# A change to a kernel

A Trainium2 kernel in raw Bass. Each change is traced through the code before it is run; then its result is given, and at the end why.

## The kernel

This version passes the check below. Parts that the changes do not touch are left out, as marked.

~~~python
from contextlib import ExitStack
import numpy as np
import concourse.bass as bass
from concourse import mybir
ALU = mybir.AluOpType
ACT = mybir.ActivationFunctionType
AX = mybir.AxisListType
F32 = mybir.dt.float32
BF16 = mybir.dt.bfloat16
I32 = mybir.dt.int32
U32 = mybir.dt.uint32
P = 128
N = 6250
D = 256
# ... lines 15 to 17 left out
KC = D // P
NB = (N + P - 1) // P
LAST = N - (NB - 1) * P
# ... lines 21 to 38 left out
EPS = 1e-5
SLOPE = 0.2
IN_RANGE = "the tables are made on the chip, every entry is a count bounded by the shapes"
MH = 64
NE = 8
# ... lines 44 to 46 left out
F1 = 1024
CAP = -(-5 * N // (4 * NE))
CT = (CAP + P - 1) // P
FMAX = 3.4028234e38
RW = 2 * D + 2
# ... lines 52 to 56 left out
        self.eng, self.sem, self.base, self.n, self.first = eng, sem, 0, 0, 0
    def did(self, ins):
        ins.then_inc(self.sem, 1)
        self.n += 1
    def sync(self):
        self.eng.wait_ge(self.sem, self.base + self.n)
# ... lines 63 to 65 left out
        self.base, self.n = self.first + k * self.per, 0
    def end(self, steps):
        assert self.n == self.per, (self.n, self.per)
        self.base, self.n = self.first + steps * self.per, 0
# ... lines 70 to 77 left out
    last = min(n for _, _, n in stages) // unroll
# ... lines 79 to 89 left out
def at_least(k, n):
    return not isinstance(k, int) or k >= n
class Chip:
    pass
def end_stage(nc, m):
    nc.clear_and_free_semaphores(m.live)
    m.live.clear()
    nc.all_engine_barrier()
def edge_steps(nc, m, a):
    with ExitStack() as ctx:
        def sb(name, shape, dt=F32):
            return ctx.enter_context(nc.sbuf_tensor("es_" + name, shape, dt))
# ... lines 102 to 111 left out
        ones = sb("ones", [1, P])
# ... lines 113 to 134 left out
        bank = [ps(f"bank{i}") for i in range(4)]
# ... lines 136 to 142 left out
        turned, turnedback, chain = m.sem("es_turned"), m.sem("es_turnedback"), m.sem("es_chain")
# ... lines 144 to 348 left out
    def sb(name, shape):
        return ctx.enter_context(nc.sbuf_tensor("pn_" + name, shape, F32))
# ... lines 351 to 364 left out
        def sb(name, shape, dt=F32):
            return ctx.enter_context(nc.sbuf_tensor("pn_" + name, shape, dt))
# ... lines 367 to 369 left out
        st = m.st
# ... lines 371 to 375 left out
        xt = sb("xt", [P, 2, D])
        xls = sb("xls", [P, 2, LW])
        bank = [ctx.enter_context(nc.psum_tensor(f"pn_bank{i}", [P, 512], F32)) for i in range(8)]
# ... lines 379 to 439 left out
                def normalise(k, u, r):
                    if at_least(k, 2):
                        dve.wait_ge(s["gram_made"], k - 1)
                    xk = x[:, k, :] if isinstance(k, int) else x[:, bass.ds(k, 1), :].rearrange("p a d -> p (a d)")
                    nc.vector.tensor_scalar(xn[:, u, 0:D], xk, m.mean[:, bass.ds(k, 1)], m.rstd[:, bass.ds(k, 1)],
                                            ALU.subtract, ALU.mult).then_inc(s["xn_ready"], 1)
# ... lines 446 to 459 left out
            def _(act):
                finish_stats(None, act, 1, nc, m, st, None, s["var"], s["std"])
                def evacuate(k, u, r):
                    act.wait_ge(s["xt_made"], k + 1)
                    if at_least(k, 2):
                        act.wait_ge(s["xr_made"], k - 1)
                        act.wait_ge(xt_stored[u], 16 * r)
                    nc.scalar.copy(xt[:, u, :], xt_ps[u][:, 0:D]).then_inc(s["xt_ready"], 1)
                pipeline(act, NB, 2, (0, evacuate))
# ... lines 469 to 481 left out
                def turn(k, u, r):
                    pe.wait_ge(s["xn_ready"], k + 1)
                    if at_least(k, 2):
                        pe.wait_ge(s["xt_ready"], k - 1)
                    for q in range(KC):
                        last = nc.tensor.transpose(xt_ps[u][:, q * P:(q + 1) * P], xn[:, u, q * P:(q + 1) * P], m.ident[:, :])
                    last.then_inc(s["xt_made"], 1)
# ... lines 489 to 508 left out
        def sb(name, shape, dt=F32):
            return ctx.enter_context(nc.sbuf_tensor("se_" + name, shape, dt))
        def ps(name, shape, dt=F32):
# ... lines 512 to 516 left out
        dlb, place = sb("dlb", [P, 2, GS * P], BF16), sb("place", [P, 1])
# ... lines 518 to 527 left out
        table = m.xl_d.rearrange("b p d -> (b p) d")
# ... lines 529 to 631 left out
def normalise_edges(nc, m, a):
    with ExitStack() as ctx:
        def sb(name, shape, dt=F32):
            return ctx.enter_context(nc.sbuf_tensor("ne_" + name, shape, dt))
# ... lines 636 to 639 left out
        bank = [ctx.enter_context(nc.psum_tensor(f"ne_bank{i}", [P, 512], F32)) for i in range(4)]
# ... lines 641 to 649 left out
            def _(pool):
                nc.gpsimd.memset(blank[:, :, 0:RW - 1], 0.0).then_inc(s["blank"], 1)
                nc.gpsimd.memset(blank[:, :, RW - 1:RW], 1.0e6).then_inc(s["blank"], 1)
# ... lines 653 to 741 left out
            def _(act):
                act.wait_ge(s["w"], 1)
                nc.scalar.activation(lnw[:, :], lnw[:, :], ACT.Ln).then_inc(s["ln"], 1)
                for q in range(4):
                    act.wait_ge(s["exps"], q + 1)
                    o = slice(q * CL // 4, (q + 1) * CL // 4)
                    nc.scalar.activation(al[:, o], al[:, o], ACT.Exp).then_inc(s["exped"], 1)
# ... lines 749 to 772 left out
def aggregate_edges(nc, m, a):
    with ExitStack() as ctx:
        def sb(name, shape, dt=F32):
            return ctx.enter_context(nc.sbuf_tensor("ae_" + name, shape, dt))
        v = sb("v", [P, 4, GS, AW])
        oh = sb("oh", [P, 2, GS, P])
        bank = [ctx.enter_context(nc.psum_tensor(f"ae_bank{i}", [P, 512], F32)) for i in range(8)]
        acc = m.big1[:, 0:NB * AW].rearrange("p (b d) -> p b d", d=AW)
        m.acc = acc
# ... lines 782 to 784 left out
        LOW = 1
# ... lines 786 to 818 left out
            def _(pool):
                def scale_high(g, w, r):
                    pool.wait_ge(landed[w], 32 * (r + 1))
                    x, ex = scaled(w, g, LOW, GS)
                    nc.gpsimd.tensor_tensor(x, x, ex, ALU.mult).then_inc(s["high_ready"], 1)
                pipeline(pool, NG, U, (0, scale_high))
# ... lines 825 to 864 left out
def of_block(t, k):
    return t[:, bass.ds(k, 1), :].rearrange("p a d -> p (a d)")
def expert_weights0(nc, m, ctx):
    FC = F0 // P
# ... lines 869 to 873 left out
    m.b2_0 = ctx.enter_context(nc.sbuf_tensor("b2_0", [P, NE, D], F32))
# ... lines 875 to 885 left out
def finish_attention(nc, m, a):
    with ExitStack() as ctx:
        def sb(name, shape, dt=F32):
            return ctx.enter_context(nc.sbuf_tensor("fa_" + name, shape, dt))
# ... lines 890 to 898 left out
        xs, xt = sb("xs", [P, 4, D]), sb("xt", [P, 4, D])
        xb, ga = sb("xb", [P, 2, D]), sb("ga", [P, 2, D])
        bank = [ctx.enter_context(nc.psum_tensor(f"fa_bank{i}", [P, 512], F32)) for i in range(6)]
# ... lines 902 to 990 left out
                def finish(k, u, r):
                    dve.wait_ge(s["gb_ready"], k + 1)
                    dve.wait_ge(s["mixed"], k + 1)
                    V.tensor_tensor(m.acc[:, bass.ds(k, 1), 0:D].rearrange("p a d -> p (a d)"), ga[:, u % 2, :], bank[u % 2][:, 0:D],
                                    ALU.add).then_inc(s["res_ready"], 1)
                def stats(k, u, r):
                    dve.wait_ge(s["res_ready"], k + 1)
                    V.bn_stats(of_block(m.st, k), m.acc[:, bass.ds(k, 1), 0:D].rearrange("p a d -> p (a d)")).then_inc(s["stat"], 1)
                pipeline(dve, NB, 4, (2, stats), (1, finish), (0, combine), (0, add))
            @block.scalar
            def _(act):
                act.wait_ge(s["sqrt_in"], 1)
                nc.scalar.activation(m.tmp1[:, :], m.tmp0[:, :], ACT.Sqrt).then_inc(s["sqrt"], 1)
# ... lines 1004 to 1047 left out
    e8 = m.e8[:, :].unsqueeze(1).to_broadcast([P, NB, NE])
# ... lines 1049 to 1058 left out
def route(nc, m, a, layer):
    with ExitStack() as ctx:
        def sb(name, shape, dt=F32):
            return ctx.enter_context(nc.sbuf_tensor(f"r{layer}_" + name, shape, dt))
        wg, bg = sb("wg", [P, KC, NE]), sb("bg", [P, NE])
        xn, xt = sb("xn", [P, 4, D]), sb("xt", [P, 4, D])
        score = sb("score", [P, NB, NE])
        mask1, mask2, both = sb("mask1", [P, NB, NE]), sb("mask2", [P, NB, NE]), sb("both", [P, NB, NE])
        tot, incl, notfirst = sb("tot", [P, NE, NB]), sb("incl", [P, NE, NB]), m.notfirst
        cand = m.w[:, 0:NB * NE].rearrange("p (b e) -> p b e", e=NE)
        slot = m.w[:, NB * NE:2 * NB * NE].rearrange("p (b e) -> p b e", e=NE)
        valid, best, tri = sb("valid", [P, NB]), sb("best", [P, NB]), sb("tri", [P, P])
        base, tiles, tint = sb("base", [P, NE]), sb("tiles", [P, NE]), sb("tint", [P, NE], I32)
        sf = sb("sf", [P, 2, NB])
        disp = sb("disp", [P, 2, 7, TW if layer == 0 else RW])
        first = sb("first", [P, NB])
        token = sb("token", [P, NB])
        didx = sb("didx", [P, 2, 2, 7], U32)
        bank = [ctx.enter_context(nc.psum_tensor(f"r{layer}_bank{i}", [P, 512], F32)) for i in range(8)]
        s = {n: m.sem(f"r{layer}_" + n) for n in ("weights masks var std xn_ready xt_made xt_ready g_made g_back counted "
                                                  "totals chain l_in exped slots d_ready r_ready t_ready indexed issued sent0 sent1 experts res_out").split()}
        sent = [s["sent0"], s["sent1"]]
        buf = (m.buf0_d, m.buf1_d)[layer]
        res = m.acc
        pairs = 2 - layer
        def rows_of(k):
            return res[:, bass.ds(k, 1), 0:D].rearrange("p a d -> p (a d)")
# ... lines 1086 to 1142 left out
                def normalise(k, u, r):
                    if at_least(k, 4):
                        dve.wait_ge(s["xt_made"], k - 3)
                    V.tensor_scalar(xn[:, u, :], rows_of(k), m.mean[:, bass.ds(k, 1)], m.rstd[:, bass.ds(k, 1)],
                                    ALU.subtract, ALU.mult).then_inc(s["xn_ready"], 1)
                def gate(k, u, r):
                    dve.wait_ge(s["g_made"], k + 1)
                    V.tensor_tensor(of_block(score, k), bank[4 + u % 2][:, 0:NE], bg[:, :], ALU.add).then_inc(s["g_back"], 1)
# ... lines 1151 to 1172 left out
                    V.tensor_tensor(both[:, :, :], mask1[:, :, :], mask2[:, :, :], ALU.add).then_inc(s["counted"], 1)
                else:
                    V.tensor_copy(both[:, :, :], mask1[:, :, :]).then_inc(s["counted"], 1)
# ... lines 1176 to 1241 left out
                            V.tensor_copy(disp[:, v // 7, :, at], what[:, bass.ds(g * 7, 7)]).then_inc(s["t_ready"], 1)
# ... lines 1243 to 1254 left out
                def evacuate(k, u, r):
                    act.wait_ge(s["xt_made"], k + 1)
                    if at_least(k, 4):
                        act.wait_ge(s["g_made"], k - 3)
                    nc.scalar.copy(xt[:, u, :], bank[u][:, 0:D]).then_inc(s["xt_ready"], 1)
# ... lines 1260 to 1263 left out
                    def residual(k, v, r):
                        if v % 7 == 0 and at_least(k, 14):
                            act.wait_ge(sent[v // 7], 16 * 7 * r)
                        nc.scalar.copy(disp[:, v // 7, v % 7, D:2 * D], rows_of(k)).then_inc(s["r_ready"], 1)
# ... lines 1268 to 1271 left out
                def turn(k, u, r):
                    pe.wait_ge(s["xn_ready"], k + 1)
                    if at_least(k, 4):
                        pe.wait_ge(s["xt_ready"], k - 3)
                    for q in range(KC):
                        last = nc.tensor.transpose(bank[u][:, q * P:(q + 1) * P], xn[:, u, q * P:(q + 1) * P], m.ident[:, :])
                    last.then_inc(s["xt_made"], 1)
# ... lines 1279 to 1292 left out
                nc.tensor.matmul(bank[7][:, 0:NB * NE], m.ones[:, :], flat, start=True, stop=True).then_inc(s["totals"], 1)
def experts0(nc, m, a):
    with ExitStack() as ctx:
        def sb(name, shape, dt=F32):
            return ctx.enter_context(nc.sbuf_tensor("e0_" + name, shape, dt))
        FC = F0 // P
        w1, b1, w2, b2 = m.w1_0, m.b1_0, m.w2_0, m.b2_0
        xs, xt = sb("xs", [P, 2, TW]), sb("xt", [P, 2, D])
        which, idx = sb("which", [P, T0]), sb("idx", [P, T0], U32)
        hb, hg, ht = sb("hb", [P, F0]), sb("hg", [P, F0]), sb("ht", [P, 2, F0])
        y = sb("y", [P, 2, D])
        bank = [ctx.enter_context(nc.psum_tensor(f"e0_bank{i}", [P, 512], F32)) for i in range(8)]
# ... lines 1305 to 1308 left out
        with nc.Block() as block:
            @block.sync
            def _(sp):
                def load(j, u, r):
                    if at_least(j, 2):
                        sp.wait_ge(s["xt_made"], j - 1)
                        sp.wait_ge(s["indexed"], j - 1)
                    sp.dma_start(xs[:, u, :], m.buf0_d[bass.ds(j * P, P), :]).then_inc(x_in[u], 16)
                pipeline(sp, T0, 2, (0, load))
            @block.vector
            def _(dve):
# ... lines 1320 to 1335 left out
                def turned(j, u, r):
                    dve.wait_ge(s["ht_made"], j + 1)
                    if at_least(j, 2):
                        dve.wait_ge(s["y_made"], j - 1)
                    V.tensor_copy(ht[:, u, :], ht_ps[u][:, :]).then_inc(s["ht_ready"], 1)
# ... lines 1341 to 1351 left out
            def _(pool):
                for j in range(T0):
# ... lines 1354 to 1356 left out
                    nc.gpsimd.indirect_dma_start(m.y0_d, bass.IndirectOffsetOnAxis(ap=idx[:, j:j + 1], axis=0), y[:, j % 2, :], None,
                                                 bounds_check=2 * NP - 1, oob_is_err=False).then_inc(y_out[j % 2], 16)
# ... lines 1359 to 1361 left out
            def _(act):
                def evacuate(j, u, r):
                    act.wait_ge(s["xt_made"], j + 1)
                    if at_least(j, 2):
                        act.wait_ge(s["h_made"], j - 1)
                    nc.scalar.copy(xt[:, u, :], xt_ps[u][:, 0:D]).then_inc(s["xt_ready"], 1)
# ... lines 1368 to 1374 left out
            def _(pe):
                def turn(j, u, r):
                    pe.wait_ge(x_in[u], 16 * (r + 1))
                    if at_least(j, 2):
                        pe.wait_ge(s["xt_ready"], j - 1)
                    for c in range(KC):
                        last = nc.tensor.transpose(xt_ps[u][:, c * P:(c + 1) * P], xs[:, u, c * P:(c + 1) * P], m.ident[:, :])
                    last.then_inc(s["xt_made"], 1)
# ... lines 1383 to 1414 left out
def combine_and_project(nc, m, a):
    with ExitStack() as ctx:
        def sb(name, shape, dt=F32):
            return ctx.enter_context(nc.sbuf_tensor("cp_" + name, shape, dt))
        G = 7
        NGR = NB // G
        y = sb("y", [P, 2, 2, G, D])
        w1 = sb("w1", [P, KC, MH])
        xn, xt = sb("xn", [P, G, D]), sb("xt", [P, G, D])
        bank = [ctx.enter_context(nc.psum_tensor(f"cp_bank{i}", [P, 512], F32)) for i in range(6)]
# ... lines 1425 to 1429 left out
        with nc.Block() as block:
# ... lines 1431 to 1449 left out
            def _(dve):
# ... lines 1451 to 1453 left out
                def combine(g, u, r):
                    dve.wait_ge(y_in[u], 32 * (r + 1))
                    c.at(g)
                    y0, res = y[:, u, 0, :, :], m.acc[:, bass.ds(g * G, G), 0:D]
# ... lines 1458 to 1465 left out
                    st = m.st[:, bass.ds(g * G, G), :]
                    mean, rstd, tmp0, tmp1 = (group(t, g) for t in (m.mean, m.rstd, m.tmp0, m.tmp1))
# ... lines 1468 to 1476 left out
                    V.tensor_scalar(tmp0, tmp0, 1.0 / D, EPS, ALU.mult, ALU.add).then_inc(s["var"], 1)
# ... lines 1478 to 1486 left out
                def scale(g, u, r):
                    for i in range(G):
                        k = g * G + i
                        dve.wait_ge(s["h_made"], k + 1)
                        V.tensor_scalar(of_block(m.table, k), bank[4 + i % 2][:, 0:MH], m.dinv[:, bass.ds(k, 1)], None,
                                        ALU.mult).then_inc(s["t_ready"], 1)
                pipeline(dve, NGR, 2, (0, combine), (0, scale))
            @block.scalar
            def _(act):
                def finish(g, u, r):
# ... lines 1497 to 1508 left out
            def _(pe):
                def turn(g, i):
# ... lines 1511 to 1517 left out
                def project(g, i):
# ... lines 1519 to 1536 left out
def convolve(nc, m, a, which):
    with ExitStack() as ctx:
        def sb(name, shape, dt=F32):
            return ctx.enter_context(nc.sbuf_tensor(f"v{which}_" + name, shape, dt))
# ... lines 1541 to 1543 left out
        xt = sb("xt", [P, D])
        bank = [ctx.enter_context(nc.psum_tensor(f"v{which}_bank{i}", [P, 512], F32)) for i in range(8)]
        s = {n: m.sem(f"v{which}_" + n) for n in "in0 in1 tiles_in oh_ready summed added started xt_in weights".split()}
        landed = [s["in0"], s["in1"]]
        iota = bank[3 + which][:, 0:P]
        table = m.t_d.rearrange("b p n -> (b p) n")
        if which == 0:
# ... lines 1551 to 1553 left out
            var, std, rstd = sb("var", [P, 2, H]), sb("std", [P, 2, H]), sb("rstd", [P, 2, H])
# ... lines 1555 to 1559 left out
        else:
            w2, b2 = sb("w2", [P, KC, D]), sb("b2", [P, D])
            ht, xb = sb("ht", [P, KC, P]), sb("xb", [P, D])
            wqt, w1 = sb("wqt", [P, KC, D]), sb("w1", [P, KC, D])
            bq, b1 = sb("bq", [P, KC]), sb("b1", [P, KC])
# ... lines 1565 to 1571 left out
        with nc.Block() as block:
# ... lines 1573 to 1624 left out
            def _(dve):
# ... lines 1626 to 1655 left out
                def variance(k, u, r):
                    dve.wait_ge(s["squared"], k + 1)
                    V.tensor_reduce(var[:, :, :], sq[:, :, :, :], AX.X, ALU.add).then_inc(s["summed16"], 1)
                    dve.wait_ge(s["summed16"], k + 1)
                    if at_least(k, 1):
                        dve.wait_ge(s["std_ready"], k)
                    V.tensor_scalar(var[:, :, :], var[:, :, :], 1.0 / HC, EPS, ALU.mult, ALU.add).then_inc(s["var_ready"], 1)
                def scale(k, u, r):
# ... lines 1664 to 1669 left out
                    wide = rstd[:, :, :].unsqueeze(3).to_broadcast([P, 2, H, HC])
# ... lines 1671 to 1682 left out
                def normalise(k, u, r):
# ... lines 1684 to 1689 left out
                def finish(k, u, r):
# ... lines 1691 to 1694 left out
                    res = of_block(m.acc, k)[:, 0:D]
                    V.tensor_tensor(res, res, xb[:, :], ALU.add).then_inc(s["res_ready"], 1)
                def refresh():
                    dve.wait_ge(s["added"], NS)
                    part = lambda t, c: t[:, 7 * c:7 * c + 7, :]
                    dinv = lambda c: m.dinv[:, 7 * c:7 * c + 7].unsqueeze(2).to_broadcast([P, 7, MH])
# ... lines 1701 to 1712 left out
                def fold():
                    c = Chain(dve, s["chain"])
                    wide = lambda row: row[:, :].unsqueeze(1).to_broadcast([P, P // HC, HC])
# ... lines 1716 to 1745 left out
            def _(act):
# ... lines 1747 to 1763 left out
                if which == 0:
                    pipeline(act, NB, 1, (1, root), (0, square))
                    act.wait_ge(s["kv_used"], NB)
                    for q in range(KC):
                        nc.scalar.copy(m.gram[:, q, 0:P + 1], bank[4 + q][:, 0:P + 1]).then_inc(s["sums_out"], 1)
                        nc.scalar.copy(m.gram[:, q, P + 1:2 * P + 1], bank[6 + q][:, 0:P]).then_inc(s["sums_out"], 1)
# ... lines 1770 to 1774 left out
            def _(pe):
                def total(g, u):
# ... lines 1777 to 1780 left out
                    at = slots_of(nc, m, mybir.EngineType.PE, g * GS, GS)
# ... lines 1782 to 1786 left out
                def project(k, u, r):
# ... lines 1788 to 1824 left out
                else:
# ... lines 1826 to 1833 left out
                                             start=(h == 0), stop=(h == KC - 1))
                    for q in range(KC):
                        for h in range(KC):
                            last = nc.tensor.matmul(bank[7][:, q:q + 1], kvw[:, h, q * P:(q + 1) * P], bq[:, h:h + 1],
                                                    start=(h == 0), stop=(h == KC - 1))
                    last.then_inc(s["m2_made"], 1)
# ... lines 1840 to 1900 stand in the diff
    eng.dma_start(w2[:, u, :, :], a["L1_ffn_w2"][bass.ds(e, 1)].rearrange("a (f p) d -> p (a f) d", p=P)).then_inc(loaded, 16)
def experts1(nc, m, a):
    with ExitStack() as ctx:
        def sb(name, shape, dt=F32):
            return ctx.enter_context(nc.sbuf_tensor("e1_" + name, shape, dt))
        FC, UT = F1 // P, CT // 2
        UR = UT * P
        used = (UR, CAP - UR)
        NU = 2 * NE
# ... lines 1910 to 1916 stand in the diff
        consts, bad = sb("consts", [P, 3]), sb("bad", [P, 3, UT, D], mybir.dt.uint8)
        bank = [ctx.enter_context(nc.psum_tensor(f"e1_bank{i}", [P, 512], F32)) for i in range(8)]
        xt_ps, h_ps, y_ps = bank[0:2], bank[2:5], bank[5:8]
        s = {n: m.sem("e1_" + n) for n in ("biases w0 w1 x0 x1 x2 x3 y0 y1 xt_made xt_ready h_made h_ready down "
                                           "y_made y_ready indexed finished issued chain").split()}
        w_in, y_out = [s["w0"], s["w1"]], [s["y0"], s["y1"]]
        x_in = [s[f"x{u}"] for u in range(4)]
        with nc.Block() as block:
            @block.sync
            def _(sp):
                sp.dma_start(b1[:, :, :], a["L1_ffn_b1"].rearrange("e (f p) -> p e f", p=P), allow_slow_non_contiguous=True)\
                    .then_inc(s["biases"], 16)
                sp.dma_start(b2[:, :, :].rearrange("p e f -> p (e f)"), a["L1_ffn_b2"].rearrange("e f -> (e f)").partition_broadcast(P))\
                    .then_inc(s["biases"], 16)
                def load(j, v, r):
                    if at_least(j, 4):
                        sp.wait_ge(s["finished"], j - 3)
                    sp.dma_start(xs[v], m.buf1_d[bass.ds(j * UR, UR), :].rearrange("(t p) d -> p t d", p=P)).then_inc(x_in[v], 16)
# ... lines 1935 to 1940 left out
            def _(pool):
                def scatter(j, v, r):
# ... lines 1943 to 1947 left out
                    for t in range(UT):
                        nc.gpsimd.indirect_dma_start(m.out, bass.IndirectOffsetOnAxis(ap=idx[:, u, t:t + 1], axis=0),
                                                     y[:, u, t, :], None, bounds_check=N - 1, oob_is_err=False).then_inc(y_out[u], 16)
                pipeline(pool, NU, 4, (0, scatter))
                for u in range(2):
                    pool.wait_ge(y_out[u], 16 * UT * NU // 2)
            @block.vector
            def _(dve):
                V = nc.vector
                def turned(j, v, r):
                    dve.wait_ge(s["xt_made"], j + 1)
# ... lines 1959 to 1964 left out
                    for q in range(KC):
                        V.tensor_copy(xt[:, q, :], xt_ps[q][:, :]).then_inc(s["xt_ready"], 1)
                def finish(j, v, r):
                    e, u = 2 * r + v // 2, v % 2
                    if at_least(j, 2):
                        dve.wait_ge(y_out[u], 16 * UT * (2 * r + v // 2))
                    for t in range(UT):
                        dve.wait_ge(s["y_made"], UT * j + t + 1)
                        V.tensor_tensor(y[:, u, t, :], y_ps[(UT * v + t) % 2][:, 0:D], of_block(b2, e), ALU.add).then_inc(s["y_ready"], 1)
                    V.tensor_copy(idx[:, u, :], xs[v][:, :, RW - 1]).then_inc(s["indexed"], 1)
                    dve.wait_ge(s["y_ready"], UT * (j + 1))
# ... lines 1976 to 2007 left out
            def _(pe):
                def turn(j, v, r):
                    pe.wait_ge(x_in[v], 16 * (r + 1))
                    if at_least(j, 1):
                        pe.wait_ge(s["xt_ready"], KC * j)
# ... lines 2013 to 2015 left out
                    last.then_inc(s["xt_made"], 1)
                def up(j, v, r):
# ... lines 2018 to 2020 left out
                    pe.wait_ge(s["xt_ready"], KC * (j + 1))
# ... lines 2022 to 2028 left out
                def down(j, v, r):
                    u = v // 2
                    pe.wait_ge(s["h_ready"], FC * (j + 1))
                    for t in range(UT):
                        if t >= 2 or at_least(j, 1):
                            pe.wait_ge(s["y_ready"], UT * j + t - 1)
# ... lines 2035 to 2038 left out
                    nc.tensor.transpose(xt_ps[0][0:1, 0:P], m.ident[:, 0:1], m.ident[:, :]).then_inc(s["down"], 1)
                pipeline(pe, NU, 4, (1, up), (0, turn), (1, down))
def memory(nc, ctx):
    m = Chip()
    def sb(name, shape, dt=F32):
        return ctx.enter_context(nc.sbuf_tensor(name, shape, dt))
    def dram(name, shape, dt=F32):
        return nc.dram_tensor(name, shape, dt).ap()
    m.live = []
    def sem(name):
        m.live.append(nc.alloc_semaphore(name=name))
        return m.live[-1]
    m.sem = sem
# ... lines 2052 to 2055 left out
    m.ident, m.iota, m.ones = sb("ident", [P, P]), sb("iota", [P, P]), sb("ones", [P, P])
# ... lines 2057 to 2065 left out
    m.buf1_d = dram("buf1_d", [NE * CT * P, RW])
    m.dinv, m.prob, m.st, m.e8 = sb("dinv", [P, NB]), sb("prob", [P, NB]), sb("st", [P, NB, 6]), sb("e8", [P, NE])
    m.slots, m.erow, m.etab = sb("slots", [P, 2, NB], U32), sb("erow", [P, T0]), sb("etab", [1, T0], I32)
    m.xj_d = dram("xj_d", [2 * NG, P, GS // 2 * LW])
    m.ex = sb("ex", [P, NS * H])
    m.mean, m.rstd = sb("mean", [P, NB]), sb("rstd", [P, NB])
    m.tmp0, m.tmp1 = sb("tmp0", [P, NB]), sb("tmp1", [P, NB])
    m.kvt, m.bd = sb("kvt", [P, KC, P]), sb("bd", [P, KC, P])
    gram = sb("gram", [P, KC * (D + 1)])
    m.gram = gram[:, :].rearrange("p (c n) -> p c n", c=KC)
    m.notfirst = gram[:, 0:NE * NB].rearrange("p (e b) -> p e b", e=NE)
# ... lines 2077 to 2084 stand in the diff
        m = memory(nc, ctx)
        m.out = out
        with ExitStack() as proj:
            projection_weights(nc, m, proj)
            edge_steps(nc, m, a)
            end_stage(nc, m)
            project_nodes(nc, m, a)
            end_stage(nc, m)
        for stage in (score_edges, normalise_edges, aggregate_edges, finish_attention):
            stage(nc, m, a)
            end_stage(nc, m)
        with ExitStack() as ffn:
            expert_weights0(nc, m, ffn)
            route(nc, m, a, 0)
            end_stage(nc, m)
            experts0(nc, m, a)
            end_stage(nc, m)
        combine_and_project(nc, m, a)
        end_stage(nc, m)
# ... lines 2104 to 2112 stand in the diff
def laid_out(inputs):
    arrays = {n: np.ascontiguousarray(v) for n, v in inputs.items() if n not in ("L0_mix_Wk", "L0_mix_Wv", "L0_mix_Wfc")}
    for name, turned in TURNED.items():
        arrays[turned] = np.ascontiguousarray(np.asarray(inputs[name]).T)
    qkv = np.asarray(inputs["L1_mix_w_qkv"]).reshape(D, H, 3 * HC)
    arrays["WqT1"] = np.ascontiguousarray(qkv[:, :, 0:HC].reshape(D, D).T)
    return arrays
def kernel(**inputs):
# ... lines 2121 to 2124 left out
    a = {n: nc.dram_tensor("in_" + n, v.shape, mybir.dt.from_np(v.dtype), kind="ExternalInput").ap() for n, v in arrays.items()}
# ... lines 2126 to 2129 left out
~~~

## The check

Each version is built for the chip and then run in the instruction-level simulator with its race detector on. The run must end, and the outputs must be finite and agree with the reference within bounds. A version can fail by a data race, a semaphore race, a deadlock, NaN or inf, wrong values, a read of memory that it has not written, or a refusal by the build. The simulator fills memory that was never written with NaN and refuses most reads of bytes that still belong to an earlier tile. The race detector takes semaphore waits and drains, with what follows from them, as order. Queue order serves between TensorE's matmuls and transposes, except in the row-tile case below; on another engine it does not order a compute instruction's write after an earlier compute instruction's read, whatever the distance. It also counts as data races, when nothing orders them, two engines on one PSUM bank and 32-partition quadrant, reads included; two matmuls from different row tiles of one tiling mode into one bank and quadrant; and two Pool instructions in which different Q7 cores both read or both write the same 16 partitions, the cores being counted from each operand's start partition. A wait on an engine's compute instruction covers its earlier compute instructions. Most reads of SBUF or PSUM bytes last written under another tensor's name are refused, padding included.

## Change 1, to the kernel above

~~~diff
--- before.py
+++ after.py
@@ -1840,61 +1840,282 @@
                     pe.wait_ge(s["folded"], 2)
                     pe.wait_ge(s["weights"], 32)
                     pipeline(pe, NR, 1, even, (1, down, NB), (0, up, NB), odd)
-def finish_convolution(nc, m, a):
+def finish_and_route1(nc, m, a):
     with ExitStack() as ctx:
         def sb(name, shape, dt=F32):
-            return ctx.enter_context(nc.sbuf_tensor("fc_" + name, shape, dt))
+            return ctx.enter_context(nc.sbuf_tensor("fr_" + name, shape, dt))
+        G = 7
+        NGR = NB // G
         w2, ut, us = sb("w2", [MH + 1, D]), sb("ut", [MH + 1, 4, P]), sb("us", [P, 4, MH])
-        bank = [ctx.enter_context(nc.psum_tensor(f"fc_bank{i}", [P, 512], F32)) for i in range(6)]
-        s = {n: m.sem("fc_" + n) for n in "weights ones u_ready ut_made ut_ready made res_ready stat".split()}
+        wg, bg = sb("wg", [P, KC, NE]), sb("bg", [P, NE])
+        xt, disp = sb("xt", [P, 4, D]), sb("disp", [P, 2, G, RW])
+        score, mask, cand, gap = (sb(n, [P, G, NE]) for n in ("score", "mask", "cand", "gap"))
+        best, least, sf = sb("best", [P, G]), sb("least", [P, G]), sb("sf", [P, G])
+        tot, incl = sb("tot", [P, NE, G]), sb("incl", [P, 2, NE, G])
+        notfirst, start, limit = sb("notfirst", [P, NE, G]), sb("start", [P, NE]), sb("limit", [P, NE])
+        valid, absent = sb("valid", [P, NB]), sb("absent", [P, NB])
+        token, tri = sb("token", [P, NB]), sb("tri", [P, P])
+        bank = [ctx.enter_context(nc.psum_tensor(f"fr_bank{i}", [P, 512], F32)) for i in range(8)]
+        s = {n: m.sem("fr_" + n) for n in ("weights masks ones u_ready ut_made ut_ready made res_ready stat chain var std xn_ready "
+                                           "xt_made xt_ready g_made g_back l_in exped counted totals t_ready p_ready r_ready slots "
+                                           "sent0 sent1 experts res_out").split()}
+        sent = [s["sent0"], s["sent1"]]
+        def rows_of(k):
+            return m.acc[:, k, 0:D]
+        def gates(g):
+            return bank[6][:, 64 * (g % 2):64 * (g % 2) + G * NE].rearrange("p (b e) -> p b e", e=NE)
+        def ranks(g):
+            return bank[7][:, 128 * (g % 2):128 * (g % 2) + G * NE]
+        def totals(g):
+            return bank[7][:, 128 * (g % 2) + 64:128 * (g % 2) + 64 + G * NE]
         with nc.Block() as block:
             @block.sync
             def _(sp):
                 sp.dma_start(w2[0:MH, :], a["L1_gnn_W2"]).then_inc(s["weights"], 16)
                 sp.dma_start(w2[MH:MH + 1, :], a["L1_gnn_b2"].rearrange("(a n) -> a n", a=1)).then_inc(s["weights"], 16)
+                sp.dma_start(wg[:, :, :], a["L1_ffn_gate_w"].rearrange("(c p) n -> p c n", p=P)).then_inc(s["weights"], 16)
+                sp.dma_start(bg[:, :], a["L1_ffn_gate_b"].partition_broadcast(P)).then_inc(s["weights"], 16)
+                for g in range(NGR):
+                    b0, b1 = G * g, min(G * g + G, NB - 1)
+                    sp.wait_ge(s["res_ready"], G * (g + 1))
+                    sp.dma_start(m.out[b0 * P:b1 * P, :].rearrange("(b p) d -> p b d", p=P), m.acc[:, b0:b1, 0:D]).then_inc(s["res_out"], 16)
+                sp.dma_start(m.out[(NB - 1) * P:N, :], m.acc[0:LAST, NB - 1, 0:D]).then_inc(s["res_out"], 16)
+                sp.wait_ge(s["res_out"], 16 * (NGR + 1))
+            @block.gpsimd
+            def _(pool):
+                nc.gpsimd.memset(tri[:, :], 1.0).then_inc(s["masks"], 1)
+                nc.gpsimd.memset(valid[:, :], 1.0).then_inc(s["masks"], 1)
+                nc.gpsimd.memset(notfirst[:, :, :], 1.0).then_inc(s["masks"], 1)
+                nc.gpsimd.iota(m.e8[:, :], [[1, NE]], base=-NE, channel_multiplier=0,
+                               allow_small_or_imprecise_dtypes=True).then_inc(s["masks"], 1)
+                nc.gpsimd.iota(token[:, :], [[P, NB]], base=0, channel_multiplier=1,
+                               allow_small_or_imprecise_dtypes=True).then_inc(s["masks"], 1)
+                nc.gpsimd.iota(start[:, :], [[CT * P, NE]], base=0, channel_multiplier=0,
+                               allow_small_or_imprecise_dtypes=True).then_inc(s["masks"], 1)
+                nc.gpsimd.iota(limit[:, :], [[CT * P, NE]], base=CAP, channel_multiplier=0,
+                               allow_small_or_imprecise_dtypes=True).then_inc(s["masks"], 1)
+                pool.wait_ge(s["masks"], 7)
+                nc.gpsimd.affine_select(out=tri[:, :], in_=tri[:, :], compare_op=ALU.is_ge, fill=0.0, base=-1,
+                                        pattern=[[1, P]], channel_multiplier=-1).then_inc(s["masks"], 1)
+                nc.gpsimd.affine_select(out=valid[:, :], in_=valid[:, :], compare_op=ALU.is_ge, fill=0.0, base=N - 1,
+                                        pattern=[[-P, NB]], channel_multiplier=-1).then_inc(s["masks"], 1)
+                nc.gpsimd.affine_select(out=notfirst[:, :, :], in_=notfirst[:, :, :], compare_op=ALU.is_ge, fill=0.0, base=-1,
+                                        pattern=[[0, NE], [1, G]], channel_multiplier=0).then_inc(s["masks"], 1)
+                for g in range(NGR):
+                    pool.wait_ge(s["r_ready"], G * (g + 1))
+                    pool.wait_ge(s["t_ready"], g + 1)
+                    pool.wait_ge(s["p_ready"], g + 1)
+                    pool.wait_ge(s["slots"], g + 1)
+                    for i in range(G):
+                        k = G * g + i
+                        nc.gpsimd.indirect_dma_start(m.buf1_d, bass.IndirectOffsetOnAxis(ap=m.slots[:, 0, k:k + 1], axis=0),
+                                                     disp[:, g % 2, i, :], None, bounds_check=m.buf1_d.shape[0] - 1,
+                                                     oob_is_err=False).then_inc(sent[g % 2], 16)
+                for u in range(2):
+                    pool.wait_ge(sent[u], 16 * G * ((NGR + 1 - u) // 2))
             @block.vector
             def _(dve):
+                c = Chain(dve, s["chain"])
                 V = nc.vector
                 V.memset(ut[MH:MH + 1, :, :], 1.0).then_inc(s["ones"], 1)
-                def scale(k, u, r):
-                    if at_least(k, 4):
+                def scale(k):
+                    if k >= 4:
                         dve.wait_ge(s["ut_made"], k - 3)
-                    V.tensor_scalar(us[:, u, :], of_block(m.agg, k), m.dinv[:, bass.ds(k, 1)], None, ALU.mult).then_inc(s["u_ready"], 1)
-                def finish(k, u, r):
+                    V.tensor_scalar(us[:, k % 4, :], m.agg[:, k, :], m.dinv[:, k:k + 1], None, ALU.mult).then_inc(s["u_ready"], 1)
+                def finish(k):
                     dve.wait_ge(s["made"], k + 1)
-                    res = of_block(m.acc, k)[:, 0:D]
-                    V.scalar_tensor_tensor(res, bank[4 + u % 2][:, 0:D], 0.0, res, ALU.max, ALU.add).then_inc(s["res_ready"], 1)
-                def stats(k, u, r):
+                    V.scalar_tensor_tensor(rows_of(k), bank[2 + k % 2][:, 0:D], 0.0, rows_of(k), ALU.max, ALU.add).then_inc(s["res_ready"], 1)
+                def stats(k):
                     dve.wait_ge(s["res_ready"], k + 1)
-                    V.bn_stats(of_block(m.st, k), of_block(m.acc, k)[:, 0:D]).then_inc(s["stat"], 1)
-                pipeline(dve, NB, 4, (0, scale), (5, finish), (6, stats))
+                    V.bn_stats(m.st[:, k, :], rows_of(k)).then_inc(s["stat"], 1)
+                def variance(g):
+                    part = slice(G * g, G * g + G)
+                    st, mean, tmp0, tmp1 = m.st[:, part, :], m.mean[:, part], m.tmp0[:, part], m.tmp1[:, part]
+                    dve.wait_ge(s["stat"], G * (g + 1))
+                    c.did(V.tensor_tensor(tmp0, st[:, :, 1], st[:, :, 4], ALU.subtract))
+                    c.did(V.tensor_tensor(tmp1, st[:, :, 2], st[:, :, 5], ALU.add))
+                    c.did(V.tensor_tensor(mean, st[:, :, 1], st[:, :, 4], ALU.add))
+                    c.sync()
+                    c.did(V.tensor_tensor(tmp0, tmp0, tmp0, ALU.mult))
+                    c.did(V.tensor_scalar(mean, mean, 0.5, None, ALU.mult))
+                    c.sync()
+                    c.did(V.scalar_tensor_tensor(tmp0, tmp0, D / 4.0, tmp1, ALU.mult, ALU.add))
+                    c.sync()
+                    V.tensor_scalar(tmp0, tmp0, 1.0 / D, EPS, ALU.mult, ALU.add).then_inc(s["var"], 1)
+                def normalise(g):
+                    part = slice(G * g, G * g + G)
+                    dve.wait_ge(s["std"], g + 1)
+                    c.did(V.reciprocal(m.rstd[:, part], m.tmp1[:, part]))
+                    if g >= 2:
+                        dve.wait_ge(sent[g % 2], 16 * G * (g // 2))
+                    V.tensor_copy(disp[:, g % 2, :, RW - 1], token[:, part]).then_inc(s["t_ready"], 1)
+                    c.sync()
+                    for i in range(G):
+                        k = G * g + i
+                        V.tensor_scalar(disp[:, g % 2, i, 0:D], rows_of(k), m.mean[:, k:k + 1], m.rstd[:, k:k + 1],
+                                        ALU.subtract, ALU.mult).then_inc(s["xn_ready"], 1)
+                def choose(g):
+                    part = slice(G * g, G * g + G)
+                    wide = lambda t: t[:, :].unsqueeze(2).to_broadcast([P, G, NE])
+                    e8 = m.e8[:, :].unsqueeze(1).to_broadcast([P, G, NE])
+                    dve.wait_ge(s["g_made"], G * (g + 1))
+                    V.tensor_tensor(score[:, :, :], gates(g), bg[:, :].unsqueeze(1).to_broadcast([P, G, NE]), ALU.add).then_inc(s["g_back"], 1)
+                    dve.wait_ge(s["g_back"], g + 1)
+                    c.did(V.tensor_reduce(best[:, :], score[:, :, :], AX.X, ALU.max))
+                    c.sync()
+                    c.did(V.tensor_tensor(cand[:, :, :], score[:, :, :], wide(best), ALU.is_equal))
+                    V.tensor_tensor(gap[:, :, :], score[:, :, :], wide(best), ALU.subtract).then_inc(s["l_in"], 1)
+                    c.sync()
+                    c.did(V.tensor_tensor(cand[:, :, :], cand[:, :, :], e8, ALU.mult))
+                    c.sync()
+                    c.did(V.tensor_reduce(least[:, :], cand[:, :, :], AX.X, ALU.min))
+                    c.sync()
+                    c.did(V.tensor_tensor(mask[:, :, :], e8, wide(least), ALU.is_equal))
+                    c.sync()
+                    V.tensor_tensor(mask[:, :, :], mask[:, :, :], valid[:, part].unsqueeze(2).to_broadcast([P, G, NE]), ALU.mult)\
+                        .then_inc(s["counted"], 1)
+                def place(g):
+                    part = slice(G * g, G * g + G)
+                    now = incl[:, g % 2, :, :]
+                    flat = lambda t: t.rearrange("p e b -> p (e b)")
+                    over, slot = score, cand
+                    dve.wait_ge(s["totals"], g + 1)
+                    c.did(V.tensor_copy(tot[:, :, :], totals(g).rearrange("p (b e) -> p e b", e=NE)))
+                    c.sync()
+                    c.did(V.tensor_tensor(tot[:, :, 0], tot[:, :, 0], start[:, :] if g == 0 else incl[:, (g - 1) % 2, :, G - 1], ALU.add))
+                    c.sync()
+                    c.did(V.tensor_tensor_scan(flat(now), flat(notfirst[:, :, :]), flat(tot[:, :, :]), 0.0, ALU.mult, ALU.add))
+                    c.sync()
+                    c.did(V.tensor_tensor(slot[:, :, :], now.rearrange("p e b -> p b e"), totals(g).rearrange("p (b e) -> p b e", e=NE), ALU.subtract))
+                    c.sync()
+                    c.did(V.tensor_tensor(slot[:, :, :], slot[:, :, :], ranks(g).rearrange("p (b e) -> p b e", e=NE), ALU.add))
+                    c.sync()
+                    c.did(V.tensor_tensor(over[:, :, :], slot[:, :, :], limit[:, :].unsqueeze(1).to_broadcast([P, G, NE]), ALU.is_ge))
+                    c.sync()
+                    c.did(V.scalar_tensor_tensor(slot[:, :, :], over[:, :, :], 1.0e6, slot[:, :, :], ALU.mult, ALU.add))
+                    c.sync()
+                    c.did(V.tensor_tensor(slot[:, :, :], mask[:, :, :], slot[:, :, :], ALU.mult))
+                    c.sync()
+                    c.did(V.tensor_reduce(sf[:, :], slot[:, :, :], AX.X, ALU.add))
+                    dve.wait_ge(s["exped"], g + 1)
+                    c.did(V.tensor_reduce(best[:, :], gap[:, :, :], AX.X, ALU.add))
+                    c.sync()
+                    c.did(V.reciprocal(m.prob[:, part], best[:, :]))
+                    V.tensor_tensor(m.slots[:, 0, part], sf[:, :], absent[:, part], ALU.add).then_inc(s["slots"], 1)
+                    c.sync()
+                    V.tensor_copy(disp[:, g % 2, :, RW - 2], m.prob[:, part]).then_inc(s["p_ready"], 1)
+                for k in range(5):
+                    scale(k)
+                dve.wait_ge(s["masks"], 10)
+                c.did(V.tensor_scalar(absent[:, :], valid[:, :], -1.0, -1.0e6, ALU.add, ALU.mult))
+                for g in range(NGR + 1):
+                    if g < NGR:
+                        for k in range(G * g, G * g + G):
+                            if k + 5 < NB:
+                                scale(k + 5)
+                            finish(k)
+                            if k > G * g:
+                                stats(k - 1)
+                        stats(G * g + G - 1)
+                        variance(g)
+                    if g >= 1:
+                        choose(g - 1)
+                    if g < NGR:
+                        normalise(g)
+                    if g >= 1:
+                        place(g - 1)
             @block.scalar
             def _(act):
-                def evacuate(k, u, r):
+                for e in range(2):
+                    load_expert_weights1(act, m, a, e, e, s["experts"])
+                def turned(k):
                     act.wait_ge(s["ut_made"], k + 1)
-                    if at_least(k, 4):
+                    if k >= 4:
                         act.wait_ge(s["made"], k - 3)
-                    nc.scalar.copy(ut[0:MH, u, :], bank[u][0:MH, 0:P]).then_inc(s["ut_ready"], 1)
-                pipeline(act, NB, 4, (0, evacuate))
+                    nc.scalar.copy(ut[0:MH, k % 4, :], bank[k % 2][0:MH, 0:P]).then_inc(s["ut_ready"], 1)
+                def normal_turned(k):
+                    act.wait_ge(s["xt_made"], k + 1)
+                    if k >= 4:
+                        act.wait_ge(s["g_made"], k - 3)
+                    nc.scalar.copy(xt[:, k % 4, :], bank[4 + k % 2][:, 0:D]).then_inc(s["xt_ready"], 1)
+                def residual(k):
+                    g = k // G
+                    if g >= 2 and k % G == 0:
+                        act.wait_ge(sent[g % 2], 16 * G * (g // 2))
+                    act.wait_ge(s["res_ready"], k + 1)
+                    nc.scalar.copy(disp[:, g % 2, k % G, D:2 * D], rows_of(k)).then_inc(s["r_ready"], 1)
+                for k in range(4):
+                    turned(k)
+                for g in range(NGR + 1):
+                    for k in range(G * g, G * g + G):
+                        if k + 4 < NB:
+                            turned(k + 4)
+                        if g >= 1:
+                            normal_turned(k - G)
+                            residual(k - G)
+                    if g < NGR:
+                        act.wait_ge(s["var"], g + 1)
+                        nc.scalar.activation(m.tmp1[:, G * g:G * g + G], m.tmp0[:, G * g:G * g + G], ACT.Sqrt).then_inc(s["std"], 1)
+                    if g >= 1:
+                        act.wait_ge(s["l_in"], g)
+                        nc.scalar.activation(gap[:, :, :], gap[:, :, :], ACT.Exp).then_inc(s["exped"], 1)
+                act.wait_ge(s["experts"], 64)
             @block.tensor
             def _(pe):
-                def turn(k, u, r):
-                    if at_least(k, 4):
-                        pe.wait_ge(s["ut_ready"], k - 3)
+                def turn(k):
                     pe.wait_ge(s["u_ready"], k + 1)
-                    nc.tensor.matmul(bank[u][0:MH, 0:P], us[:, u, :], m.ident[:, :], start=True, stop=True).then_inc(s["ut_made"], 1)
-                def project(k, u, r):
+                    if k >= 2:
+                        pe.wait_ge(s["ut_ready"], k - 1)
+                    nc.tensor.matmul(bank[k % 2][0:MH, 0:P], us[:, k % 4, :], m.ident[:, :], start=True, stop=True).then_inc(s["ut_made"], 1)
+                def project(k):
                     pe.wait_ge(s["ut_ready"], k + 1)
-                    if at_least(k, 2):
+                    if k >= 2:
                         pe.wait_ge(s["res_ready"], k - 1)
-                    nc.tensor.matmul(bank[4 + u % 2][:, 0:D], ut[:, u, :], w2[:, :], start=True, stop=True).then_inc(s["made"], 1)
-                pe.wait_ge(s["weights"], 32)
+                    nc.tensor.matmul(bank[2 + k % 2][:, 0:D], ut[:, k % 4, :], w2[:, :], start=True, stop=True).then_inc(s["made"], 1)
+                def turn_normal(k):
+                    pe.wait_ge(s["xn_ready"], k + 1)
+                    if k >= 2:
+                        pe.wait_ge(s["xt_ready"], k - 1)
+                    for q in range(KC):
+                        last = nc.tensor.transpose(bank[4 + k % 2][:, q * P:(q + 1) * P],
+                                                   disp[:, k // G % 2, k % G, q * P:(q + 1) * P], m.ident[:, :])
+                    last.then_inc(s["xt_made"], 1)
+                def gate(k):
+                    g, i = k // G, k % G
+                    pe.wait_ge(s["xt_ready"], k + 1)
+                    if i == 0 and g >= 2:
+                        pe.wait_ge(s["g_back"], g - 1)
+                    for q in range(KC):
+                        last = nc.tensor.matmul(gates(g)[:, i, :], xt[:, k % 4, q * P:(q + 1) * P], wg[:, q, :],
+                                                start=(q == 0), stop=(q == KC - 1))
+                    last.then_inc(s["g_made"], 1)
+                pe.wait_ge(s["weights"], 64)
                 pe.wait_ge(s["ones"], 1)
-                pipeline(pe, NB, 4, (0, turn), (3, project))
+                for k in range(4):
+                    turn(k)
+                project(0)
+                for g in range(NGR + 1):
+                    for k in range(G * g, G * g + G):
+                        if k + 4 < NB:
+                            turn(k + 4)
+                        if k + 1 < NB:
+                            project(k + 1)
+                        if g >= 1:
+                            turn_normal(k - G)
+                            if k > G * g:
+                                gate(k - G - 1)
+                    if g >= 1:
+                        gate(G * g - 1)
+                        pe.wait_ge(s["counted"], g)
+                        if g >= 3:
+                            pe.wait_ge(s["slots"], g - 2)
+                        flat = mask[:, :, :].rearrange("p b e -> p (b e)")
+                        nc.tensor.matmul(ranks(g - 1), tri[:, :], flat, start=True, stop=True)
+                        nc.tensor.matmul(totals(g - 1), m.ones[:, :], flat, start=True, stop=True).then_inc(s["totals"], 1)
 def weights1(m):
-    W = KC * F1
-    return (m.big0[:, 0:2 * W].rearrange("p (u c f) -> p u c f", u=2, c=KC),
-            m.big0[:, 2 * W:4 * W].rearrange("p (u f d) -> p u f d", u=2, d=D))
+    W, at = KC * F1, NB * MH
+    return (m.big0[:, at:at + 2 * W].rearrange("p (u c f) -> p u c f", u=2, c=KC),
+            m.big0[:, at + 2 * W:at + 4 * W].rearrange("p (u f d) -> p u f d", u=2, d=D))
 def load_expert_weights1(eng, m, a, u, e, loaded):
     w1, w2 = weights1(m)
     eng.dma_start(w1[:, u, :, :], a["L1_ffn_w1"][bass.ds(e, 1)].rearrange("a (c p) f -> p (a c) f", p=P)).then_inc(loaded, 16)
@@ -1910,7 +2131,7 @@
         w1, w2 = weights1(m)
         b1, b2 = sb("b1", [P, NE, FC]), sb("b2", [P, NE, D])
         b1e = sb("b1e", [P, 2, FC])
-        room = [m.ex[:, i * UT * RW:(i + 1) * UT * RW] for i in range(3)] + [m.big0[:, 4 * KC * F1:4 * KC * F1 + UT * RW]]
+        room = [m.ex[:, i * UT * RW:(i + 1) * UT * RW] for i in range(3)] + [m.big0[:, 0:UT * RW]]
         xs, xt = [one.rearrange("p (t d) -> p t d", d=RW) for one in room], sb("xt", [P, KC, UR])
         ht, y = sb("ht", [P, FC, UR]), sb("y", [P, 2, UT, D])
         idx = sb("idx", [P, 2, UT], U32)
@@ -2077,8 +2298,8 @@
     m.t_d = dram("t_d", [NB, P, MH])
     m.m2, m.c2 = sb("m2", [P, KC, D]), sb("c2", [P, KC])
     m.big0, m.big1 = sb("big0", [P, 2 * CL]), sb("big1", [P, 2 * CL + 8])
-    m.table = m.big0[:, 0:NB * MH].rearrange("p (b n) -> p b n", n=MH)
-    m.agg = m.big0[:, NB * MH:2 * NB * MH].rearrange("p (b n) -> p b n", n=MH)
+    m.agg = m.big0[:, 0:NB * MH].rearrange("p (b n) -> p b n", n=MH)
+    m.table = m.big0[:, NB * MH:2 * NB * MH].rearrange("p (b n) -> p b n", n=MH)
     return m
 def build(nc, a, out):
     with ExitStack() as ctx:
@@ -2104,9 +2325,7 @@
         for which in range(2):
             convolve(nc, m, a, which)
             end_stage(nc, m)
-        finish_convolution(nc, m, a)
-        end_stage(nc, m)
-        route(nc, m, a, 1)
+        finish_and_route1(nc, m, a)
         end_stage(nc, m)
         experts1(nc, m, a)
 TURNED = {"L0_gnn_W_l": "W_lT", "L0_gnn_W_r": "W_rT", "L0_mix_Wk": "WkT", "L0_mix_Wv": "WvT", "L0_mix_Wfc": "WfcT"}
~~~

### Trace

**Step 1, the hunks in order.**
- `finish_convolution` becomes `finish_and_route1`. It adds gate, ranking and scatter in groups of G=7, NGR=7 (NB=49), uses 8 PSUM banks and 29 semaphores, issues output stores from SP and weight loads from ACT.
- `weights1` moves up by `at = NB*MH` in `m.big0`.
- In `experts1`, `room[3]` moves to `m.big0[:, 0:UT*RW]`.
- `m.agg` and `m.table` swap places in `big0`.
- `build` calls the fused stage and drops `route(nc, m, a, 1)`.

**Step 2, big0 bytes.** at=49·64=3136 and W=2·1024=2048, so the weights cover columns 3136 to 11328. Does that fit in 2·CL? CL is not printed, but `acc = m.big1[:, 0:NB*AW]` with slices `0:D` needs 49·256=12544 ≤ 2·CL+8, hence 2·CL ≥ 12536. It fits. `m.agg` is columns 0 to 3136, which the ACT loads never touch while `scale` reads it. The weights lie over `m.table`, which nothing in this stage reads, and the previous stage ends in `end_stage`'s barrier. CAP=977, CT=8, UT=4, so `room[3]` is columns 0 to 2056: clear of the weights, and agg is dead by then. Hidden convolve lines use the two views by name as far as printed.

**Step 3, space.** Bytes per partition: `disp` is 2·7·514·4=28784, `xt` 4096, `ut` 2048, the other tiles small, about 40 KB. The removed layer-1 route held the same `disp`, two 4 KiB tiles and several 1568-byte ones, so it was larger. Eight banks match route.

**Step 4, masks.** Three memsets and four iotas give 7; `pool.wait_ge(s["masks"], 7)` precedes the selects, which reach 10. DVE waits 10 before `absent`. Who orders PE's read of `tri`? `pe.wait_ge(s["counted"], g)`, whose DVE instruction follows that wait. `tri` is 1 where column > partition, so `ranks` is an exclusive count. `notfirst` is 0 at b=0 only. `absent` is 1e6 on rows ≥ 6250. `bg` is read only after `g_made`, and PE waited `weights` 64 (four DMAs).

**Step 5, the front pipeline.** PE does turn(0..3), project(0), then at k: turn(k+4), project(k+1). At k=0, turn(4) needs `ut_ready` 3 from ACT's initial turned(0..2). turned(4) needs `made` 1, from project(0). At k=6, turn(10) needs `u_ready` 11 (DVE scale(10), issued at k=5) and `ut_ready` 9; project(7) needs `res_ready` 6. scale(11) at k=6 needs `ut_made` 8, from turn(7) at PE k=3. No cycle. At the tail, k=44 issues turn(48), k=47 issues project(48). Banks 0 and 1 are rewritten after `ut_ready` k-1, banks 2 and 3 after `res_ready` k-1, so no reader shares a bank with a write.

**Step 6, order across engines at g=1.** DVE: finish(7..13), variance(1), choose(0), normalise(1), place(0). PE k=7: turn_normal(0) needs `xn_ready` 1 from normalise(0), which needs `std` 1; ACT issues that Sqrt after turned(10), and `var` 1 needs `made` 7 only. gate(0) at k=8 needs `xt_ready` 1. PE then reaches gate(6) and waits `counted` 1; choose(0) needs `g_made` 7 and variance(1), whose `made` 14 came from project(13) at PE k=12. ACT runs Sqrt(1), then waits `l_in` 1 and does Exp; place(0) needs `exped` 1 and `totals` 1. All are reachable. At g=7 the guards drop turn, project and Sqrt; choose(6) and place(6) close.

**Step 7, bank 6.** Both parities of `gates` share one bank. Can gate(7) write while choose(0) reads? Before gate(7) PE passed `counted` 1, a later DVE instruction than the read, and a wait covers earlier ones. The two accumulating matmuls per k are adjacent, so a later `start=True`, which by the Trainium skill's PSUM page clears the bank's bits, interrupts no open group.

**Step 8, bank 7.** place(g-1) reads `ranks` and `totals` at DVE pass g. PE's next write there waits `counted` g+1, made by choose(g) at pass g+1, after place(g-1). A collision, which that page says is judged by bank and quadrant, is excluded even without the `slots` wait. Each VectorE instruction in `place` takes only one PSUM tensor.

**Step 9, disp.** normalise(2) rewrites slot 0: it waits `sent[0]` ≥ 112, all seven scatters of group 0. Those needed `r_ready` 7, where ACT's residual(6) follows normal_turned(6) and thus `xt_made` 7, so PE's reads precede too. residual(21) at ACT pass 3 waits `sent[1]` for group 3, and residual(14) waits `sent[0]` 112. No group-2 scatter can count towards a group-2 wait, since it needs `t_ready` 3 and `r_ready` 21. Does the scatter wait for the normalised rows? `p_ready` g+1 is a later DVE instruction than `xn_ready`'s. Final waits: 448 and 336, matching 4 and 3 groups.

**Step 10, reused DVE scratch.** `score` doubles as `over`, `cand` as `slot`. In place, `over` is read under `c.did`, then `c.sync()`. The `score` read for `gap` carries only `l_in`; choose's later synced instructions cover it. `sf` is read by the `slots` instruction outside the chain; next pass's variance and choose sync on later instructions. `mask` is rewritten by choose(g) after place(g-1) waited `totals`, so PE is done. `gap`: ACT's Exp is awaited by `exped` before the reduce, and the reduce is synced before the next write. `mean` times 0.5 is synced before `normalise` uses it; ACT overwrites `tmp1` after `var`, past the sync on its reader.

**Step 11, values.** e8 is -8..-1; min of equal·e8 gives the first maximum. `tot[:, :, 0]` takes `start` (e·1024) or the preceding group's last `incl`; the scan resets per expert. slot = incl − totals + ranks; `is_ge` against e·1024+977 adds 1e6, outside 8192 rows, and so is skipped. The probability is 1/Σexp. Columns 0:256, 256:512, 512 and 513 of each row are all written; 513 as token agrees with `RW - 1` in `experts1`. The reader of 512 is not printed, but blank rows put only column 513 apart, which agrees.

**Step 12, stores and waits.** SP stores seven groups; the last is blocks 42 to 47, then 106 rows of block 48: 8 DMAs, `res_out` 128. `acc` is not written after `res_ready`. `experts` is 2·2·16=64, awaited on ACT.

**Step 13, weighing.** No fault was found. The riskiest access is the shared bank 7 (and 6) between PE and DVE, closed by `pe.wait_ge(s["counted"], g)`. Residual doubt lies in unprinted uses of `big0` and the input names. The forecast is a pass.

Verdict before the run: it passes the check (chance of passing: 87 in 100).

### Result

The version passed the check.

## Why change 1 passed

A near version failed with a data race:

~~~text
RaceCondition: Single-core race (core 0)
READ(fr_disp) without proper synchronization with prior op WRITE(fr_disp) which is DVE instruction #6366, but this READ is only synchronized with DVE instructions through #6365. The current op is SDMA packets on SWDGE queue 0 (qPoolDynamic) engines 0,1,2,3,4,5,6,7,8,9,10,11,12,13,14,15 (#2621 on engine 0).
Prior Instruction I-22816 : DVE TensorCopy wait:S[fr_chain]>=30 out=[dt.float32@fr_disp_set+512:[[7196, 128], [514, 7]]] in=[dt.float32@prob_set:[[49, 128], [1, 7]]]  update:S[fr_t_ready]++1
[cut]
~~~

From that version to this one:

~~~diff
--- before.py
+++ after.py
@@ -1854,8 +1854,9 @@
         tot, incl = sb("tot", [P, NE, G]), sb("incl", [P, 2, NE, G])
         notfirst, start, limit = sb("notfirst", [P, NE, G]), sb("start", [P, NE]), sb("limit", [P, NE])
-        valid, token, tri = sb("valid", [P, NB]), sb("token", [P, NB]), sb("tri", [P, P])
+        valid, absent = sb("valid", [P, NB]), sb("absent", [P, NB])
+        token, tri = sb("token", [P, NB]), sb("tri", [P, P])
         bank = [ctx.enter_context(nc.psum_tensor(f"fr_bank{i}", [P, 512], F32)) for i in range(8)]
         s = {n: m.sem("fr_" + n) for n in ("weights masks ones u_ready ut_made ut_ready made res_ready stat chain var std xn_ready "
-                                           "xt_made xt_ready g_made g_back l_in exped counted totals t_ready r_ready slots "
+                                           "xt_made xt_ready g_made g_back l_in exped counted totals t_ready p_ready r_ready slots "
                                            "sent0 sent1 experts res_out").split()}
         sent = [s["sent0"], s["sent1"]]
@@ -1903,5 +1904,6 @@
                 for g in range(NGR):
                     pool.wait_ge(s["r_ready"], G * (g + 1))
-                    pool.wait_ge(s["t_ready"], 2 * (g + 1))
+                    pool.wait_ge(s["t_ready"], g + 1)
+                    pool.wait_ge(s["p_ready"], g + 1)
                     pool.wait_ge(s["slots"], g + 1)
                     for i in range(G):
@@ -2000,10 +2002,11 @@
                     c.sync()
                     c.did(V.reciprocal(m.prob[:, part], best[:, :]))
-                    V.scalar_tensor_tensor(m.slots[:, 0, part], valid[:, part], -1.0e6, sf[:, :], ALU.mult, ALU.add).then_inc(s["slots"], 1)
-                    c.sync()
-                    V.tensor_copy(disp[:, g % 2, :, RW - 2], m.prob[:, part]).then_inc(s["t_ready"], 1)
+                    V.tensor_tensor(m.slots[:, 0, part], sf[:, :], absent[:, part], ALU.add).then_inc(s["slots"], 1)
+                    c.sync()
+                    V.tensor_copy(disp[:, g % 2, :, RW - 2], m.prob[:, part]).then_inc(s["p_ready"], 1)
                 for k in range(5):
                     scale(k)
                 dve.wait_ge(s["masks"], 10)
+                c.did(V.tensor_scalar(absent[:, :], valid[:, :], -1.0, -1.0e6, ALU.add, ALU.mult))
                 for g in range(NGR + 1):
                     if g < NGR:
~~~

The likeliest place to break is the scatter's read of column `RW - 2` in `disp`. DVE runs `normalise(g)` before `place(g - 1)`, so group 1's token copy comes before group 0's probability copy.

In the near version both copies raised `t_ready`, and Pool waited `2 * (g + 1)`. For group 0 the value 2 is reached by the token copies of groups 0 and 1; group 0's probability copy would be the third increment. Up to group 5 the count is met one copy early. Only group 6 needs all 14.

The `slots` wait does not help, because that increment sits on the instruction just before the copy. This matches the message: the copy from `prob_set` to `fr_disp_set+512` is #6366, and order reaches #6365, likely the `slots` instruction.

Here `pool.wait_ge(s["p_ready"], g + 1)` can be met only by `place(g)`'s own copy; `t_ready` now counts token copies alone. The deciding rule, from the code and message: a wait covers an instruction and those before it, not the next one.

The near version also added `valid` times -1e6 to the slots of valid rows, where `absent` now adds 0. The message does not show what that alone would do.

On a chip. No chip run of this version is shown, and a pass in the simulator leaves that open.

The trace in hindsight. The forecast was right. Step 9 decided it: it takes `p_ready` as a later DVE instruction than the `xn_ready` ones, which holds. It asks only about normalised rows, though, and never says that `p_ready` also covers the probability column, or that `normalise(g + 1)` precedes `place(g)`.

Step 9 is false in "residual(21) at ACT pass 3": `residual(k - G)` reaches 21 at k=28, which is pass 4. Its `sent[1]` wait of 112 is right, so the conclusion stands.

Step 13 ranks banks 6 and 7 as riskiest; those waits do close, but the near version broke on the scatter's read. Steps 2 and 11 rest partly on left-out lines (uses of `big0`, the reader of column 512); the pass settles those doubts for the simulator.

To carry over. Where two producers raise one semaphore and a software-pipelined order lets the next group's increment come before this group's, check which increments can meet the consumer's count, and give each producer its own semaphore if the wrong one can.
